# A change to a kernel

A Trainium2 kernel in raw Bass. Each change is traced through the code before it is run; then its result is given, and at the end why.

## The inputs

From the reference program:

~~~python
kernel_name = 'mk_adaln_d1_jaxref_r8_5e7944'
~~~

The reference program's inputs, by name, type and shape:

~~~text
L0_attn_x: float32 [16, 512, 128]
L0_attn_w_qkv: float32 [3072, 128]
L0_attn_w_out: float32 [128, 1024]
L0_ffn_Wqkv: float32 [384, 128]
L0_ffn_bqkv: float32 [384]
L0_ffn_Wo: float32 [128, 128]
L0_ffn_bo: float32 [128]
L0_ffn_g1: float32 [128]
L0_ffn_be1: float32 [128]
L0_ffn_g2: float32 [128]
L0_ffn_be2: float32 [128]
L0_ffn_Wg: float32 [8, 128]
L0_ffn_W1: float32 [8, 128, 512]
L0_ffn_b1: float32 [8, 512]
L0_ffn_W2: float32 [8, 512, 128]
L0_ffn_b2: float32 [8, 128]
L0_c: float32 [16, 128]
L0_wmod: float32 [128, 768]
~~~

## The kernel

This version passes the check below. Parts that the changes do not touch are left out, as marked.

~~~python
from contextlib import ExitStack
import concourse.bass as bass
from concourse import mybir
F32 = mybir.dt.float32
F32R = mybir.dt.float32r
BF = mybir.dt.bfloat16
I32 = mybir.dt.int32
U32 = mybir.dt.uint32
ALU = mybir.AluOpType
ACT = mybir.ActivationFunctionType
AX = mybir.AxisListType
P = 128
NB, T, C = 16, 512, 128
NH, G = 16, 8
NI = NB * G
NT = NB * T // P
NE, DF = 8, 512
NS = NT + NE
RW = 3 * C + 1
STR = NB * T + P
OOB = 1 << 20
EPS = 1e-5
WK, NW = 96, T // 64
class Chain:
    def __init__(self, eng, sem):
        self.eng, self.sem, self.n, self.todo = eng, sem, 0, []
    def add(self, *ops, waits=(), done=None):
        self.todo.append((ops, waits, done))
# ... lines 29 to 42 left out
def rsqrt(ch, y, x, t):
    dve = ch.eng
    ch.add(lambda: dve.tensor_scalar(y.bitcast(I32), x.bitcast(I32), -0.5, 1597463007.0, ALU.mult, ALU.add))
    for _ in range(3):
        ch.add(lambda: dve.tensor_tensor(t, y, y, ALU.mult))
        ch.add(lambda: dve.scalar_tensor_tensor(out=t, in0=x, scalar=-0.5, in1=t, op0=ALU.mult, op1=ALU.mult))
        ch.add(lambda: dve.scalar_tensor_tensor(out=y, in0=t, scalar=1.5, in1=y, op0=ALU.add, op1=ALU.mult))
def each(n, f):
    return [lambda j=j: f(j) for j in range(n)]
def center(ch, n, src, dst, st, mv, rs, waits=(), done=None, out_waits=()):
    dve = ch.eng
    ch.add(*each(n, lambda j: dve.bn_stats(st[:, j, :], src[:, j, :])), waits=waits)
    ch.add(*each(n, lambda j: dve.bn_aggr(mv[:, j, :], st[:, j, :])))
    ch.add(lambda: dve.tensor_scalar(rs[:, 2, :], mv[:, :, 1], EPS, None, ALU.add))
    rsqrt(ch, rs[:, 0, :], rs[:, 2, :], rs[:, 1, :])
    ch.add(*each(n, lambda j: dve.tensor_scalar(dst[:, j, :], src[:, j, :], mv[:, j, 0:1], rs[:, 0, j:j + 1],
                                                ALU.subtract, ALU.mult)), waits=out_waits, done=done)
def program(nc, a, out, debug=None):
    x_d = a["x"].rearrange("(n p) c -> p n c", p=P)
    x1_d = nc.dram_tensor("x1_scratch", [T, NB, C], F32).ap()
    xs_d = nc.dram_tensor("sorted_scratch", [NE * STR + NE * P, RW], F32).ap()
    top = ExitStack()
    with top:
        def sbt(ctx, name, shape, dt=F32):
            return ctx.enter_context(nc.sbuf_tensor(name, shape, dt))
        def sem(name):
            return top.enter_context(nc.semaphore(name))
        banks = [top.enter_context(nc.psum_tensor(f"bank{i}", [P, 512], F32)) for i in range(8)]
        ident = sbt(top, "ident", [P, P])
        identb = sbt(top, "identb", [P, P], BF)
        negib = sbt(top, "negib", [P, P], BF)
        b1t = sbt(top, "b1t", [P, NE * 4])
        modp = sbt(top, "modp", [P, 3 * C])
        s_pre = sem("a_pre")
        p1 = ExitStack()
        mod = sbt(p1, "mod", [P, NB, 3 * C])
        cos = sbt(p1, "cos", [P, T])
        sin = sbt(p1, "sin", [P, T])
        wh = sbt(p1, "wh", [P, 3 * NH * 64], F32R)
        wl = sbt(p1, "wl", [P, 3 * NH * 64], F32R)
        wo = sbt(p1, "wo", [P, G, C])
        msk = sbt(p1, "msk", [P, 2, 4, WK], BF)
        zrow = sbt(p1, "zrow", [P, RW])
        xt = [sbt(p1, f"xt{n}", [P, 4, C]) for n in range(4)]
        hh = sbt(p1, "hh", [P, 4, C])
# ... lines 88 to 96 left out
        ms = sbt(p1, "ms", [NB, 2, 3 * C])
        mg = sbt(p1, "mg", [NB, 2, C])
        selb = sbt(p1, "selb", [NB, P])
# ... lines 100 to 102 left out
        wf3 = sbt(p0, "wf3", [P, 3 * NH * 64])
        wmod = sbt(p0, "wmod", [P, 6 * C])
        mf = sbt(p0, "mf", [P, 960])
# ... lines 106 to 110 left out
        vn = [sbt(p1, f"vn{n}", [P, 512]) for n in range(4)]
        pr = [sbt(p1, f"pr{n}", [P, 2, 4, WK]) for n in range(2)]
        pT = [sbt(p1, f"pT{n}", [WK, 2, T]) for n in range(2)]
        mn = [sbt(p1, f"mn{n}", [P, 2, 4]) for n in range(2)]
        ri = [sbt(p1, f"ri{n}", [P, 8]) for n in range(2)]
        sums = [sbt(p1, f"sums{n}", [P, 8]) for n in range(2)]
        sq = sbt(p1, "sq", [P, C])
        ot = [sbt(p1, f"ot{n}", [P, T]) for n in range(2)]
        x1 = [sbt(p1, f"x1{n}", [P, 4, C]) for n in range(2)]
        s_x = [sem(f"a_x{n}") for n in range(4)]
        s_ct = sem("a_ct")
        s_wm = sem("a_wm")
        s_id = sem("a_id")
        s_wf = [sem(f"a_wf{n}") for n in range(3)]
        s_mf = sem("a_mf")
# ... lines 126 to 133 left out
        s_gt = sem("a_gt")
        s_sel = sem("a_sel")
        s_mb = sem("a_mb")
        s_mev = sem("a_mev")
        s_whi = sem("a_whi")
        s_wlo = sem("a_wlo")
        s_mk = sem("a_mk")
# ... lines 141 to 150 left out
        s_pj = sem("a_pj")
# ... lines 152 to 154 left out
        s_sc = sem("a_sc")
        s_mx = sem("a_mx")
        s_exp = sem("a_exp")
# ... lines 158 to 169 left out
        PJ, SC, TR, OB, ACC = banks[0:2], banks[2:4], banks[4:6], banks[6], banks[7]
        LS, LT, LV, LO, LR = 2, 3, 4, 5, 6
        SLOTS = NI + LR + 1
        plan = [("xn", 0)]
        for s in range(NI):
            plan += [("rope", s, 0), ("rope", s, 1)]
            if s % G == 6 and s // G + 1 < NB:
                plan.append(("xn", s // G + 1))
            plan += [("v", n) for n in ((0, 1) if s == 0 else (s + 1,)) if n < NI]
        pj_use = {w: n for n, w in enumerate(plan)}
        def vd_count(n):
            return (32 if n % 4 == 3 else 48) * (n // 4 + 1)
        with nc.Block() as blk:
            @blk.sync
            def _(sp):
                def x_in(b):
                    sp.dma_start(xt[b % 4][:, :, :], x_d[:, 4 * b:4 * b + 4, :]).then_inc(s_x[b % 4], 16)
                x_in(0)
                sp.dma_start(ct[:, :], a["ct"]).then_inc(s_ct, 16)
                sp.dma_start(wmod[:, :], a["wmod"]).then_inc(s_wm, 16)
                sp.dma_start(ident[:, :], a["ident"]).then_inc(s_id, 16)
                for n in range(3):
                    c = slice(1024 * n, 1024 * n + 1024)
                    sp.dma_start(wf3[:, c], a["wqkv"][:, c]).then_inc(s_wf[n], 16)
                sp.dma_start(cos[:, :], a["cos"]).then_inc(s_cs, 16)
                sp.dma_start(sin[:, :], a["sin"]).then_inc(s_cs, 16)
                sp.dma_start(mf[:, :], a["masks"]).then_inc(s_mf, 16)
                sp.dma_start(wo[:, :, :], a["wo"]).then_inc(s_wo, 16)
                sp.dma_start(b1t[:, :], a["b1"]).then_inc(s_b1, 16)
# ... lines 199 to 238 left out
            def _(pe):
                def bank_of(w):
                    n = pj_use[w]
                    if n >= 2:
                        v = plan[n - 2]
                        if v[0] == "rope":
                            pe.wait_ge(s_rope, 2 * v[1] + v[2] + 1)
                        elif v[0] == "v":
                            pe.wait_ge(s_ve, v[1] + 1)
                        else:
                            pe.wait_ge(s_xl, v[1] + 1)
                    return PJ[n % 2]
                def to_columns(b):
                    dst = bank_of(("xn", b))
                    pe.wait_ge(s_xn, b + 1)
                    for j in range(4):
                        ins = pe.transpose(dst[:, j * P:(j + 1) * P], xn[:, j, :], ident[:, :])
                    ins.then_inc(s_pj, 1)
                def values(n):
                    b, h, j = n // 8, n // 4 % 2, n % 4
                    o = 2048 + 512 * h
                    dst = bank_of(("v", n))
                    x0, x1_ = (t[b % 2][:, j * P:(j + 1) * P] for t in (xh, xl))
                    if n % 8 == 0:
                        pe.wait_ge(s_wlo, 3)
                        pe.wait_ge(s_xl, b + 1)
                    pe.matmul(dst[:, :], x0, wh[:, o:o + 512], start=True, stop=False)
                    pe.matmul(dst[:, :], x0, wl[:, o:o + 512], start=False, stop=False)
                    pe.matmul(dst[:, :], x1_, wh[:, o:o + 512], start=False, stop=True).then_inc(s_pj, 1)
                pe.wait_ge(s_wm, 16)
                pe.wait_ge(s_si, 3)
                for n in range(2):
                    pe.matmul(banks[2 + n][0:NB, 0:384], ctw[:, 2, :], wmod[:, 384 * n:384 * n + 384],
                              start=True, stop=True).then_inc(s_ms, 1)
                pe.wait_ge(s_id, 16)
                pe.wait_ge(s_gt, 7)
                for b in range(NB):
                    if b >= 4:
                        pe.wait_ge(s_mev, b - 3)
                    pe.matmul(banks[4 + b % 4][:, 0:384], ident[0:NB, b:b + 1].to_broadcast([NB, P]), ms[:, 0, :],
                              start=True, stop=True).then_inc(s_mb, 1)
                pe.wait_ge(s_sel, 1)
                pe.wait_ge(s_mev, NB - 3)
                pe.matmul(banks[4][:, 0:384], selb[:, :], ms[:, 1, :], start=True, stop=True).then_inc(s_mb, 1)
                to_columns(0)
                for s in range(SLOTS):
                    if s < NI:
# ... lines 286 to 288 left out
                        for j in range(2):
                            dst = bank_of(("rope", s, j))
                            o = j * NH * 64 + g * P
                            if s == 0:
                                pe.wait_ge(s_wlo, j + 1)
                            pe.matmul(dst[:, :], wh[:, o:o + P], xh[b % 2][:, :], start=True, stop=False)
                            pe.matmul(dst[:, :], wh[:, o:o + P], xl[b % 2][:, :], start=False, stop=False)
                            pe.matmul(dst[:, :], wl[:, o:o + P], xh[b % 2][:, :], start=False, stop=True).then_inc(s_pj, 1)
                    i = s - LO
                    if 0 <= i < NI:
                        b, g = divmod(i, G)
                        pe.wait_ge(s_ot, i + 1)
                        if i == 0:
                            pe.wait_ge(s_wo, 16)
                            pe.wait_ge(s_mev, NB + 1)
                        if g == 0 and b:
                            pe.wait_ge(s_y, b)
                        for j in range(4):
                            ins = pe.matmul(ACC[:, j * P:(j + 1) * P], ot[i % 2][:, j * P:(j + 1) * P], wo[:, g, :],
                                            start=(g == 0 and j == 0), stop=(g == G - 1), skip_group_check=True)
                        ins.then_inc(s_op, 1)
                    i = s - LS
                    if 0 <= i < NI:
                        if i == 0:
                            pe.wait_ge(s_mk, 4)
                        for h in range(2):
                            if i:
                                pe.wait_ge(s_exp, 2 * i - 1 + h)
                            pe.matmul(SC[h][:, 0:4 * WK], identb[:, :], msk[:, h, :, :],
                                      start=True, stop=False, skip_group_check=True)
                        pe.wait_ge(s_add, i + 1)
                        t = qk[i % 2]
                        for p in range(4):
                            for e in range(2):
                                w = 2 * p + e
                                for h in range(2):
                                    r = slice(64 * h, 64 * h + 64)
                                    ins = pe.matmul(SC[h][64 * e:64 * e + 64, p * WK:(p + 1) * WK],
                                                    t[r, 0, 32 + 64 * w:96 + 64 * w], t[r, 1, 64 * w:64 * w + WK],
                                                    start=False, stop=True, skip_group_check=True)
                        ins.then_inc(s_sc, 1)
                    i = s - LV
                    if 0 <= i < NI:
                        half = i // 4
                        if i % 4 == 0:
                            for j in range(4):
                                pe.wait_ge(s_vd[j], vd_count(4 * half + j))
                        if i == 0:
                            pe.wait_ge(s_mev, NB + 1)
                        else:
                            pe.wait_ge(s_ot, i)
                        pe.wait_ge(s_te, 2 * i + 2)
                        for w in range(NW):
# ... lines 342 to 347 left out
                    if s < NI:
                        if s % G == 6 and s // G + 1 < NB:
                            to_columns(s // G + 1)
                        for n in ((0, 1) if s == 0 else (s + 1,)):
                            if n < NI:
                                values(n)
                    i = s - LT
                    if 0 <= i < NI:
                        pe.wait_ge(s_nm, i + 1)
                        if i == 0:
                            pe.wait_ge(s_mev, NB + 1)
                        for h in range(2):
                            if i:
                                pe.wait_ge(s_te, 2 * i - 1 + h)
# ... lines 362 to 365 left out
            def _(dve):
                n = [0]
                def link(ins):
                    n[0] += 1
                    ins.then_inc(s_dv, 1)
                    dve.wait_ge(s_dv, n[0])
                def layer_stats(b):
                    x = xt[b % 4]
                    dve.wait_ge(s_x[b % 4], 16 * (b // 4 + 1))
                    for j in range(4):
                        dve.bn_stats(st[:, j, :], x[:, j, :]).then_inc(s_st, 1)
                    dve.wait_ge(s_st, 8 * b + 4)
                    if b:
                        dve.wait_ge(s_hc, 4 * b)
                    for j in range(4):
                        dve.bn_aggr(mv[:, j, :], st[:, j, :]).then_inc(s_st, 1)
                def x_low(b):
                    dve.wait_ge(s_xh, b + 1)
                    dve.tensor_tensor(xl[b % 2][:, :], PJ[pj_use[("xn", b)] % 2][:, :], xh[b % 2][:, :].bitcast(F32),
                                      ALU.subtract).then_inc(s_xl, 1)
                layer_stats(0)
                dve.wait_ge(s_e, 1)
                dve.tensor_scalar(ctw[:, 0, :], ctw[:, 0, :], 1.0, None, ALU.add).then_inc(s_si, 1)
                dve.wait_ge(s_si, 1)
                dve.reciprocal(ctw[:, 1, :], ctw[:, 0, :]).then_inc(s_si, 1)
                dve.wait_ge(s_si, 2)
                dve.tensor_tensor(ctw[:, 2, :], ct[:, :], ctw[:, 1, :], ALU.mult).then_inc(s_si, 1)
                dve.wait_ge(s_id, 16)
                dve.tensor_copy(selb[:, :].rearrange("p (r b) -> p r b", b=NB),
                                ident[0:NB, 0:NB].unsqueeze(1).to_broadcast([NB, 8, NB])).then_inc(s_sel, 1)
                for k in range(2):
                    dve.wait_ge(s_ms, k + 1)
                    dve.tensor_copy(ms[:, k, :], banks[2 + k][0:NB, 0:384]).then_inc(s_gt, 1)
                sc_, ga_ = ms[:, :, C:2 * C], ms[:, :, 2 * C:3 * C]
                dve.wait_ge(s_gt, 2)
                dve.tensor_scalar(sc_, sc_, 1.0, None, ALU.add).then_inc(s_gt, 1)
                dve.tensor_scalar(mg[:, :, :], ga_, 0.0, 2.0, ALU.is_ge, ALU.mult).then_inc(s_gt, 1)
                dve.wait_ge(s_gt, 4)
                dve.tensor_scalar(mg[:, :, :], mg[:, :, :], -1.0, None, ALU.add).then_inc(s_gt, 1)
                dve.scalar_tensor_tensor(out=ga_, in0=ga_, scalar=-1.0, in1=ga_, op0=ALU.mult, op1=ALU.max)\
                    .then_inc(s_gt, 1)
                dve.wait_ge(s_gt, 6)
                dve.scalar_tensor_tensor(out=ga_, in0=ga_, scalar=0.25, in1=mg[:, :, :], op0=ALU.max, op1=ALU.mult)\
                    .then_inc(s_gt, 1)
                for k in range(2):
                    c = slice(1024 * k, 1024 * k + 1024)
                    dve.wait_ge(s_whi, k + 1)
                    if k == 0:
                        dve.scalar_tensor_tensor(out=wl[:, c], in0=wf3[:, c], scalar=0.125, in1=wh[:, c].bitcast(F32),
                                                 op0=ALU.mult, op1=ALU.subtract).then_inc(s_wlo, 1)
                    else:
                        dve.tensor_tensor(wl[:, c], wf3[:, c], wh[:, c].bitcast(F32), ALU.subtract).then_inc(s_wlo, 1)
                x_low(0)
                c = slice(2048, 3072)
                dve.wait_ge(s_whi, 3)
                dve.tensor_tensor(wl[:, c], wf3[:, c], wh[:, c].bitcast(F32), ALU.subtract).then_inc(s_wlo, 1)
                dve.wait_ge(s_mf, 16)
                dve.tensor_copy(msk[0:64, :, 0, :], mf[0:64, 0:WK].unsqueeze(1).to_broadcast([64, 2, WK]))\
                    .then_inc(s_mk, 1)
                dve.tensor_copy(msk[0:64, :, 1:4, :],
                                mf[0:64, 320:320 + WK].unsqueeze(1).unsqueeze(1).to_broadcast([64, 2, 3, WK]))\
                    .then_inc(s_mk, 1)
                dve.tensor_copy(msk[64:128, :, :, :].rearrange("p h w k -> p (h w) k"),
                                mf[64:128, 384:384 + WK].unsqueeze(1).to_broadcast([64, 8, WK])).then_inc(s_mk, 1)
                dve.tensor_copy(identb[:, :], ident[:, :]).then_inc(s_mk, 1)
                link(dve.tensor_scalar(negib[:, :], ident[:, :], -1.0, None, ALU.mult))
                layer_stats(1)
                for s in range(SLOTS):
                    i = s - LT
                    if 0 <= i < NI:
                        dve.wait_ge(s_exp, 2 * i + 2)
                        if i >= 2:
                            dve.wait_ge(s_nm, i - 1)
                        dve.reciprocal(ri[i % 2][:, :], sums[i % 2][:, :]).then_inc(s_ri, 1)
                    i = s - LR
                    if 0 <= i < NI and i % G == G - 1:
# ... lines 442 to 445 left out
                        dve.tensor_tensor(x1[b % 2][:, :, :], ACC[:, :].rearrange("p (j c) -> p j c", j=4),
                                          mod[:, b:b + 1, 2 * C:].to_broadcast([P, 4, C]), ALU.mult).then_inc(s_y, 1)
                    i = s - LS
                    for j in range(2):
                        if s < NI:
                            u = pj_use[("rope", s, j)]
                            dve.wait_ge(s_pj, u + 1)
                            if s == 0:
                                dve.wait_ge(s_cs, 32)
# ... lines 455 to 457 left out
                            dve.tensor_tensor(mm[s % 2][:, 0, j, :], PJ[u % 2][:, :], cos[:, :], ALU.mult)
                            dve.tensor_tensor(mm[s % 2][:, 1, j, :], PJ[u % 2][:, :], sin[:, :], ALU.mult)\
                                .then_inc(s_rope, 1)
                        if 0 <= i < NI and j == 0:
                            dve.wait_ge(s_sc, i + 1)
                            if i >= 2:
                                dve.wait_ge(s_exp, 2 * i - 2)
                            for h in range(2):
                                dve.tensor_reduce(mn[i % 2][:, h, :], SC[h][:, 0:4 * WK].rearrange("p (w k) -> p w k", w=4),
                                                  AX.X, ALU.max, negate=True).then_inc(s_mx, 1)
                    if s % G == 6 and s // G + 1 < NB:
                        x_low(s // G + 1)
                    if s % G == 7 and s // G + 2 < NB:
                        layer_stats(s // G + 2)
            @blk.gpsimd
            def _(pool):
# ... lines 474 to 476 left out
                def shape(b):
                    md = mod[:, b:b + 1, :]
                    pool.wait_ge(s_st, 8 * b + 8)
                    if b:
                        pool.wait_ge(s_hc, 4 * b)
                    pool.tensor_scalar(lnr[:, :], mv[:, :, 1], EPS, None, ALU.add).then_inc(s_ln, 1)
                    pool.wait_ge(s_ln, 2 * b + 1)
                    pool.tensor_tensor(lnr[:, :], lnr[:, :], nhalf[:, :], ALU.pow).then_inc(s_ln, 1)
# ... lines 485 to 562 left out
            def _(act):
                def squares(b):
                    act.wait_ge(s_hm, 2 * b + 2)
                    if b:
                        act.wait_ge(s_rm, 2 * b - 1)
                    for j in range(4):
                        if b or j:
                            act.wait_ge(s_sq, 4 * b + j)
                        act.activation(sq[:, :], hh[:, j, :], ACT.Square, accum_out=ssq[:, j:j + 1]).then_inc(s_sq, 1)
                def x_high(b):
                    u = pj_use[("xn", b)]
                    act.wait_ge(s_pj, u + 1)
                    if b >= 2:
                        act.wait_ge(s_pj, pj_use[("rope", 8 * (b - 2) + 7, 1)] + 1)
                    act.activation(xh[b % 2][:, :], PJ[u % 2][:, :], ACT.Copy).then_inc(s_xh, 1)
                def mod_out(b):
                    act.wait_ge(s_mb, b + 1)
                    act.activation(mod[:, b, :] if b < NB else modp[:, :], banks[4 + b % 4][:, 0:384], ACT.Copy)\
                        .then_inc(s_mev, 1)
                act.wait_ge(s_ct, 16)
                act.activation(ctw[:, 0, :], ct[:, :], ACT.Exp, scale=-1.0).then_inc(s_e, 1)
                mod_out(0)
                for n in range(2):
                    c = slice(1024 * n, 1024 * n + 1024)
                    act.wait_ge(s_wf[n], 16)
                    act.activation(wh[:, c], wf3[:, c], ACT.Copy, scale=(0.125, 1.0)[n]).then_inc(s_whi, 1)
                squares(0)
                for b in range(1, NB + 1):
                    mod_out(b)
                x_high(0)
                c = slice(2048, 3072)
                act.wait_ge(s_wf[2], 16)
                act.activation(wh[:, c], wf3[:, c], ACT.Copy).then_inc(s_whi, 1)
                for s in range(SLOTS):
                    for h in range(2):
                        i = s - LS
                        if 0 <= i < NI:
                            act.wait_ge(s_mx, 2 * i + h + 1)
                            if i >= 2 and h == 0:
                                act.wait_ge(s_tr, 2 * (i - 2) + 2)
                                act.wait_ge(s_ri, i - 1)
                            if i == 0 and h == 0:
                                act.wait_ge(s_mk, 4)
                            for p in range(4):
                                ins = act.activation(pr[i % 2][:, h, p, :], SC[h][:, p * WK:(p + 1) * WK], ACT.Exp,
                                                     bias=mn[i % 2][:, h, p:p + 1],
                                                     accum_out=sums[i % 2][:, 4 * h + p:4 * h + p + 1])
                            ins.then_inc(s_exp, 1)
                        if h == 0:
                            if s < NI:
                                for n in ((0, 1) if s == 0 else (s + 1,)):
                                    if n < NI:
                                        u = pj_use[("v", n)]
                                        act.wait_ge(s_pj, u + 1)
                                        if n >= 4:
                                            act.wait_ge(s_vd[n % 4], vd_count(n - 4))
                                        else:
                                            act.wait_ge(s_wlo, 3)
                                        act.activation(vn[n % 4][:, :], PJ[u % 2][:, :], ACT.Copy).then_inc(s_ve, 1)
                            i = s - LV
                            if 0 <= i < NI:
                                act.wait_ge(s_pv, i + 1)
                                if i >= 2:
                                    act.wait_ge(s_op, i - 1)
                                act.activation(ot[i % 2][:, :], OB[:, :], ACT.Copy).then_inc(s_ot, 1)
                    i = s - LT
                    if 0 <= i < NI:
                        if i >= 2:
                            act.wait_ge(s_pv, i - 1)
                        for h in range(2):
                            act.wait_ge(s_tr, 2 * i + h + 1)
                            act.activation(pT[i % 2][:, h, :], TR[h][0:WK, :], ACT.Copy).then_inc(s_te, 1)
                    b, r = s // G + 1, s % G
                    if b < NB:
                        if r == 3:
                            squares(b)
                        if r == 6:
                            x_high(b)
        p1.close()
        if debug == 1:
            return
        phase2(nc, a, out, top, sbt, sem, banks, x1_d, xs_d,
               (ident, identb, negib, b1t, modp), debug)
def phase2(nc, a, out, top, sbt, sem, banks, x1_d, xs_d, keep, debug):
    ident, identb, negib, b1t, modp = keep
    NQ = NT // 4
# ... lines 649 to 710 left out
    s_mx = sem("s_fmx")
# ... lines 712 to 722 left out
    RING, SC, OB = banks[0:3], banks[3:6], banks[6:8]
    SLOTS = NQ + 7
    NTT = 4 * NQ
    plan = []
# ... lines 727 to 748 left out
    def ring(w):
        return RING[r_use[w] % 3]
# ... lines 751 to 888 left out
            def evac(w, dst, free=None):
                act.wait_ge(s_r, r_use[w] + 1)
                if free:
                    act.wait_ge(*free)
                act.activation(dst, ring(w)[:, :], ACT.Copy).then_inc(readers[w[0]], 1)
# ... lines 894 to 934 left out
            def link(ins):
                n[0] += 1
                ins.then_inc(s_c2, 1)
                dve.wait_ge(s_c2, n[0])
            ch, ch2, ch3 = Chain(dve, s_cc[0]), Chain(dve, s_cc[1]), Chain(dve, s_c3)
            def first(u):
                center(ch, 4, xq[u % 2], ht[u % 2], st[0], mv[0], rs[0], waits=[(s_xq[u % 2], 16 * (u // 2 + 1))],
                       out_waits=[(s_h2, 2 * (u - 2) + 1)] if u >= 2 else [], done=s_d1)
# ... lines 943 to 956 left out
            def both(k):
                for _ in range(k):
                    ch.run(1)
                    ch2.run(1)
                    ch3.run(1)
            def pick(u):
                l = lg[:, 4 * u:4 * u + 4, :]
                a, b = oh[:, 0], oh[:, 1]
                ch3.add(lambda: dve.tensor_reduce(t1[:, :], l, AX.X, ALU.max), waits=[(s_le, u + 1), (s_sl, u)])
                ch3.add(lambda: dve.tensor_tensor(b, l, t1[:, :].unsqueeze(2).to_broadcast([P, 4, NE]), ALU.is_ge))
                ch3.add(lambda: dve.tensor_tensor(b, b, w8, ALU.mult))
                ch3.add(lambda: dve.tensor_reduce(t1[:, :], b, AX.X, ALU.max))
                ch3.add(lambda: dve.tensor_tensor(a, w8, t1[:, :].unsqueeze(2).to_broadcast([P, 4, NE]), ALU.is_equal))
                ch3.add(lambda: dve.tensor_copy(ohb[:, :, :], a), done=s_oh)
            def place(u):
                a, b = oh[:, 0], oh[:, 1]
                k = ring(("rk", u))[:, 0:5 * NE].rearrange("p (j e) -> p j e", e=NE)
                ch3.add(lambda: dve.tensor_tensor(b, k[:, 0:4, :], carry[:, :].unsqueeze(1).to_broadcast([P, 4, NE]),
                                                  ALU.add), waits=[(s_r, r_use[("rk", u)] + 1)])
                ch3.add(lambda: dve.tensor_tensor(b, b, ebase, ALU.add),
                        lambda: dve.tensor_tensor(carry[:, :], carry[:, :], k[:, 4, :], ALU.add), done=s_rkd)
                ch3.add(lambda: dve.tensor_tensor(b, b, a, ALU.mult), waits=[(s_rkd, u + 1)])
                ch3.add(lambda: dve.tensor_reduce(t1[:, :], b, AX.X, ALU.add))
                ch3.add(lambda: dve.tensor_copy(slot[:, 4 * u:4 * u + 4], t1[:, :]), done=s_sl)
# ... lines 981 to 1044 left out
    sm = sbt(p3, "sm", [P, 5, NE])
# ... lines 1046 to 1054 left out
    NX, NF = NT // 4, 4
# ... lines 1056 to 1079 left out
    TY, HB, MB = banks[0:2], banks[2:4], banks[4:8]
    NQX = NS // 4
# ... lines 1082 to 1102 left out
        def _(pool):
            pool.memset(pad[:, :], 0.0).then_inc(s_pz, 1)
            pool.wait_ge(s_pz, 1)
            pool.memset(pad[:, RW - 1:RW].bitcast(I32), OOB).then_inc(s_pz, 1)
            for q in range(NQX):
                pool.wait_ge(s_zx, q + 1)
                for k in range(4):
                    pool.indirect_dma_start(out=out[:, :], out_offset=bass.IndirectOffsetOnAxis(
                        ap=xs[q % NX][:, k, 3 * C:RW].bitcast(U32), axis=0), in_=ox[q % 2][:, k, :], in_offset=None,
                        bounds_check=NB * T - 1, oob_is_err=False).then_inc(s_fin[q % NF], 16)
            for h in range(NF):
                pool.wait_ge(s_fin[h], 64 * len(range(h, NQX, NF)))
# ... lines 1115 to 1117 left out
            def turn(r):
                q, k = divmod(r, 2)
                pe.wait_ge(s_xs[q % NX], 64 * (q // NX + 1))
                if r >= 2:
                    pe.wait_ge(s_yl, r - 1)
                for h in range(2):
                    ins = pe.transpose(TY[r % 2][:, h * P:(h + 1) * P], xs[q % NX][:, 2 * k + h, 0:C], ident[:, :])
                ins.then_inc(s_ty, 1)
            def up(t, e):
                r, h = divmod(t, 2)
                pe.wait_ge(s_yl, r + 1)
                if t >= 2:
                    pe.wait_ge(s_hx, t - 1)
                y0, y1 = (y[r % 2][:, h * P:(h + 1) * P] for y in (yh, yl))
                for c in range(4):
                    o = HB[t % 2][:, c * P:(c + 1) * P]
                    pe.matmul(o, w1h[:, bass.ds(e * DF + c * P, P)], y0, start=True, stop=False)
                    pe.matmul(o, w1h[:, bass.ds(e * DF + c * P, P)], y1, start=False, stop=False)
                    ins = pe.matmul(o, w1l[:, bass.ds(e * DF + c * P, P)], y0, start=False, stop=True)
                ins.then_inc(s_hm, 1)
            def down(t, e):
                q, k = divmod(t, 4)
                pe.wait_ge(s_hx, t + 1)
                if t >= 4:
                    pe.wait_ge(s_b2, t - 3)
                for c in range(4):
                    ins = pe.matmul(MB[k][:, 0:C], hx[t % 3][:, c, :],
                                    w2f[:, bass.ds(e * DF + c * C, C)], start=(c == 0), stop=(c == 3))
                ins.then_inc(s_m2, 1)
# ... lines 1147 to 1167 left out
            def high(r):
                act.wait_ge(s_ty, r + 1)
                if r >= 2:
                    act.wait_ge(s_hm, 2 * (r - 1))
                act.activation(yh[r % 2][:, :], TY[r % 2][:, 0:2 * P], ACT.Copy).then_inc(s_yh, 1)
# ... lines 1173 to 1187 left out
            def link(ins):
                n[0] += 1
                ins.then_inc(s_rt, 1)
                dve.wait_ge(s_rt, n[0])
# ... lines 1192 to 1212 left out
            def low(r):
                dve.wait_ge(s_yh, r + 1)
                if r >= 2:
                    dve.wait_ge(s_hm, 2 * (r - 1))
                dve.tensor_tensor(yl[r % 2][:, :], TY[r % 2][:, 0:2 * P], yh[r % 2][:, :], ALU.subtract)\
                    .then_inc(s_yl, 1)
# ... lines 1219 to 1251 left out
def _tables():
# ... lines 1253 to 1267 left out
    blk = np.tile(blk, (1, 4)).astype(np.float32)
    tri = (np.arange(P)[:, None] < np.arange(P)[None, :]).astype(np.float32)
    con = np.concatenate([np.tile(8.0 - np.arange(NE, dtype=np.float32), (P, 4)),
                          np.tile(float(STR) * np.arange(NE, dtype=np.float32), (P, 4)),
# ... lines 1272 to 1294 left out
def kernel(**inputs):
# ... lines 1296 to 1302 left out
    args = {k: nc.dram_tensor(f"in_{k}", v.shape, _mybir.dt.from_np(v.dtype), kind="ExternalInput").ap()
            for k, v in data.items()}
    out = nc.dram_tensor("out_0", (NB * T, C), _mybir.dt.float32, kind="ExternalOutput").ap()
# ... lines 1306 to 1309 left out
~~~

## The check

Each version is built for the chip and then run in the instruction-level simulator with its race detector on. The run must end, and the outputs must be finite and agree with the reference within bounds. A version can fail by a data race, a semaphore race, a deadlock, NaN or inf, wrong values, a read of memory that it has not written, or a refusal by the build. The simulator fills memory that was never written with NaN and refuses most reads of bytes that still belong to an earlier tile.

## Change 1, to the kernel above

~~~diff
--- before.py
+++ after.py
@@ -81,7 +81,7 @@
         wh = sbt(p1, "wh", [P, 3 * NH * 64], F32R)
         wl = sbt(p1, "wl", [P, 3 * NH * 64], F32R)
         wo = sbt(p1, "wo", [P, G, C])
-        msk = sbt(p1, "msk", [P, 2, 4, WK], BF)
+        msk = sbt(p1, "msk", [P, 2, WK])
         zrow = sbt(p1, "zrow", [P, RW])
         xt = [sbt(p1, f"xt{n}", [P, 4, C]) for n in range(4)]
         hh = sbt(p1, "hh", [P, 4, C])
@@ -111,6 +111,7 @@
         vn = [sbt(p1, f"vn{n}", [P, 512]) for n in range(4)]
         pr = [sbt(p1, f"pr{n}", [P, 2, 4, WK]) for n in range(2)]
         pT = [sbt(p1, f"pT{n}", [WK, 2, T]) for n in range(2)]
+        ms_ = [sbt(p1, f"sm{n}", [P, 2, 4, WK]) for n in range(2)]
         mn = [sbt(p1, f"mn{n}", [P, 2, 4]) for n in range(2)]
         ri = [sbt(p1, f"ri{n}", [P, 8]) for n in range(2)]
         sums = [sbt(p1, f"sums{n}", [P, 8]) for n in range(2)]
@@ -119,7 +120,7 @@
         x1 = [sbt(p1, f"x1{n}", [P, 4, C]) for n in range(2)]
         s_x = [sem(f"a_x{n}") for n in range(4)]
         s_ct = sem("a_ct")
-        s_wm = sem("a_wm")
+        s_wm = [sem("a_wm0"), sem("a_wm1")]
         s_id = sem("a_id")
         s_wf = [sem(f"a_wf{n}") for n in range(3)]
         s_mf = sem("a_mf")
@@ -175,6 +176,8 @@
             plan += [("rope", s, 0), ("rope", s, 1)]
             if s % G == 6 and s // G + 1 < NB:
                 plan.append(("xn", s // G + 1))
+            if s % G == 3 and s // G + 2 <= NB:
+                plan.append(("mod", s // G + 2))
             plan += [("v", n) for n in ((0, 1) if s == 0 else (s + 1,)) if n < NI]
         pj_use = {w: n for n, w in enumerate(plan)}
         def vd_count(n):
@@ -186,8 +189,11 @@
                     sp.dma_start(xt[b % 4][:, :, :], x_d[:, 4 * b:4 * b + 4, :]).then_inc(s_x[b % 4], 16)
                 x_in(0)
                 sp.dma_start(ct[:, :], a["ct"]).then_inc(s_ct, 16)
-                sp.dma_start(wmod[:, :], a["wmod"]).then_inc(s_wm, 16)
-                sp.dma_start(ident[:, :], a["ident"]).then_inc(s_id, 16)
+                for n in range(2):
+                    c = slice(384 * n, 384 * n + 384)
+                    sp.dma_start(wmod[:, c], a["wmod"][:, c]).then_inc(s_wm[n], 16)
+                    if n == 0:
+                        sp.dma_start(ident[:, :], a["ident"]).then_inc(s_id, 16)
                 for n in range(3):
                     c = slice(1024 * n, 1024 * n + 1024)
                     sp.dma_start(wf3[:, c], a["wqkv"][:, c]).then_inc(s_wf[n], 16)
@@ -245,6 +251,8 @@
                             pe.wait_ge(s_rope, 2 * v[1] + v[2] + 1)
                         elif v[0] == "v":
                             pe.wait_ge(s_ve, v[1] + 1)
+                        elif v[0] == "mod":
+                            pe.wait_ge(s_mev, v[1] + 1)
                         else:
                             pe.wait_ge(s_xl, v[1] + 1)
                     return PJ[n % 2]
@@ -254,6 +262,13 @@
                     for j in range(4):
                         ins = pe.transpose(dst[:, j * P:(j + 1) * P], xn[:, j, :], ident[:, :])
                     ins.then_inc(s_pj, 1)
+                def spread(b, dst):
+                    row = ident[0:NB, b:b + 1].to_broadcast([NB, P]) if b < NB else selb[:, :]
+                    if b == NB:
+                        pe.wait_ge(s_sel, 1)
+                        pe.wait_ge(s_gt, 12)
+                    pe.matmul(dst[:, 0:384], row, ms[:, b // NB, :], start=True, stop=True)\
+                        .then_inc(s_mb if b < 2 else s_pj, 1)
                 def values(n):
                     b, h, j = n // 8, n // 4 % 2, n % 4
                     o = 2048 + 512 * h
@@ -265,21 +280,15 @@
                     pe.matmul(dst[:, :], x0, wh[:, o:o + 512], start=True, stop=False)
                     pe.matmul(dst[:, :], x0, wl[:, o:o + 512], start=False, stop=False)
                     pe.matmul(dst[:, :], x1_, wh[:, o:o + 512], start=False, stop=True).then_inc(s_pj, 1)
-                pe.wait_ge(s_wm, 16)
                 pe.wait_ge(s_si, 3)
                 for n in range(2):
+                    pe.wait_ge(s_wm[n], 16)
                     pe.matmul(banks[2 + n][0:NB, 0:384], ctw[:, 2, :], wmod[:, 384 * n:384 * n + 384],
                               start=True, stop=True).then_inc(s_ms, 1)
                 pe.wait_ge(s_id, 16)
-                pe.wait_ge(s_gt, 7)
-                for b in range(NB):
-                    if b >= 4:
-                        pe.wait_ge(s_mev, b - 3)
-                    pe.matmul(banks[4 + b % 4][:, 0:384], ident[0:NB, b:b + 1].to_broadcast([NB, P]), ms[:, 0, :],
-                              start=True, stop=True).then_inc(s_mb, 1)
-                pe.wait_ge(s_sel, 1)
-                pe.wait_ge(s_mev, NB - 3)
-                pe.matmul(banks[4][:, 0:384], selb[:, :], ms[:, 1, :], start=True, stop=True).then_inc(s_mb, 1)
+                for b in range(2):
+                    pe.wait_ge(s_gt, 6)
+                    spread(b, banks[4 + b])
                 to_columns(0)
                 for s in range(SLOTS):
                     if s < NI:
@@ -300,7 +309,6 @@
                         pe.wait_ge(s_ot, i + 1)
                         if i == 0:
                             pe.wait_ge(s_wo, 16)
-                            pe.wait_ge(s_mev, NB + 1)
                         if g == 0 and b:
                             pe.wait_ge(s_y, b)
                         for j in range(4):
@@ -309,13 +317,8 @@
                         ins.then_inc(s_op, 1)
                     i = s - LS
                     if 0 <= i < NI:
-                        if i == 0:
-                            pe.wait_ge(s_mk, 4)
-                        for h in range(2):
-                            if i:
-                                pe.wait_ge(s_exp, 2 * i - 1 + h)
-                            pe.matmul(SC[h][:, 0:4 * WK], identb[:, :], msk[:, h, :, :],
-                                      start=True, stop=False, skip_group_check=True)
+                        if i:
+                            pe.wait_ge(s_mx, 2 * i)
                         pe.wait_ge(s_add, i + 1)
                         t = qk[i % 2]
                         for p in range(4):
@@ -325,7 +328,7 @@
                                     r = slice(64 * h, 64 * h + 64)
                                     ins = pe.matmul(SC[h][64 * e:64 * e + 64, p * WK:(p + 1) * WK],
                                                     t[r, 0, 32 + 64 * w:96 + 64 * w], t[r, 1, 64 * w:64 * w + WK],
-                                                    start=False, stop=True, skip_group_check=True)
+                                                    start=True, stop=True, skip_group_check=True)
                         ins.then_inc(s_sc, 1)
                     i = s - LV
                     if 0 <= i < NI:
@@ -333,9 +336,7 @@
                         if i % 4 == 0:
                             for j in range(4):
                                 pe.wait_ge(s_vd[j], vd_count(4 * half + j))
-                        if i == 0:
-                            pe.wait_ge(s_mev, NB + 1)
-                        else:
+                        if i:
                             pe.wait_ge(s_ot, i)
                         pe.wait_ge(s_te, 2 * i + 2)
                         for w in range(NW):
@@ -348,6 +349,8 @@
                     if s < NI:
                         if s % G == 6 and s // G + 1 < NB:
                             to_columns(s // G + 1)
+                        if s % G == 3 and s // G + 2 <= NB:
+                            spread(s // G + 2, bank_of(("mod", s // G + 2)))
                         for n in ((0, 1) if s == 0 else (s + 1,)):
                             if n < NI:
                                 values(n)
@@ -355,7 +358,7 @@
                     if 0 <= i < NI:
                         pe.wait_ge(s_nm, i + 1)
                         if i == 0:
-                            pe.wait_ge(s_mev, NB + 1)
+                            pe.wait_ge(s_mev, 2)
                         for h in range(2):
                             if i:
                                 pe.wait_ge(s_te, 2 * i - 1 + h)
@@ -393,40 +396,36 @@
                 dve.wait_ge(s_id, 16)
                 dve.tensor_copy(selb[:, :].rearrange("p (r b) -> p r b", b=NB),
                                 ident[0:NB, 0:NB].unsqueeze(1).to_broadcast([NB, 8, NB])).then_inc(s_sel, 1)
-                for k in range(2):
+                def gates(k):
+                    sc_, ga_ = ms[:, k, C:2 * C], ms[:, k, 2 * C:3 * C]
                     dve.wait_ge(s_ms, k + 1)
                     dve.tensor_copy(ms[:, k, :], banks[2 + k][0:NB, 0:384]).then_inc(s_gt, 1)
-                sc_, ga_ = ms[:, :, C:2 * C], ms[:, :, 2 * C:3 * C]
-                dve.wait_ge(s_gt, 2)
-                dve.tensor_scalar(sc_, sc_, 1.0, None, ALU.add).then_inc(s_gt, 1)
-                dve.tensor_scalar(mg[:, :, :], ga_, 0.0, 2.0, ALU.is_ge, ALU.mult).then_inc(s_gt, 1)
-                dve.wait_ge(s_gt, 4)
-                dve.tensor_scalar(mg[:, :, :], mg[:, :, :], -1.0, None, ALU.add).then_inc(s_gt, 1)
-                dve.scalar_tensor_tensor(out=ga_, in0=ga_, scalar=-1.0, in1=ga_, op0=ALU.mult, op1=ALU.max)\
-                    .then_inc(s_gt, 1)
-                dve.wait_ge(s_gt, 6)
-                dve.scalar_tensor_tensor(out=ga_, in0=ga_, scalar=0.25, in1=mg[:, :, :], op0=ALU.max, op1=ALU.mult)\
-                    .then_inc(s_gt, 1)
-                for k in range(2):
+                    dve.wait_ge(s_gt, 6 * k + 1)
+                    dve.tensor_scalar(sc_, sc_, 1.0, None, ALU.add).then_inc(s_gt, 1)
+                    dve.tensor_scalar(mg[:, k, :], ga_, 0.0, 2.0, ALU.is_ge, ALU.mult).then_inc(s_gt, 1)
+                    dve.wait_ge(s_gt, 6 * k + 3)
+                    dve.tensor_scalar(mg[:, k, :], mg[:, k, :], -1.0, None, ALU.add).then_inc(s_gt, 1)
+                    dve.scalar_tensor_tensor(out=ga_, in0=ga_, scalar=-1.0, in1=ga_, op0=ALU.mult, op1=ALU.max)\
+                        .then_inc(s_gt, 1)
+                    dve.wait_ge(s_gt, 6 * k + 5)
+                    dve.scalar_tensor_tensor(out=ga_, in0=ga_, scalar=0.25, in1=mg[:, k, :], op0=ALU.max, op1=ALU.mult)\
+                        .then_inc(s_gt, 1)
+                gates(0)
+                for k in range(3):
                     c = slice(1024 * k, 1024 * k + 1024)
                     dve.wait_ge(s_whi, k + 1)
                     if k == 0:
-                        dve.scalar_tensor_tensor(out=wl[:, c], in0=wf3[:, c], scalar=0.125, in1=wh[:, c].bitcast(F32),
+                        dve.scalar_tensor_tensor(out=wl[:, c], in0=wf3[:, c], scalar=-0.125, in1=wh[:, c].bitcast(F32),
                                                  op0=ALU.mult, op1=ALU.subtract).then_inc(s_wlo, 1)
                     else:
                         dve.tensor_tensor(wl[:, c], wf3[:, c], wh[:, c].bitcast(F32), ALU.subtract).then_inc(s_wlo, 1)
+                gates(1)
                 x_low(0)
-                c = slice(2048, 3072)
-                dve.wait_ge(s_whi, 3)
-                dve.tensor_tensor(wl[:, c], wf3[:, c], wh[:, c].bitcast(F32), ALU.subtract).then_inc(s_wlo, 1)
                 dve.wait_ge(s_mf, 16)
-                dve.tensor_copy(msk[0:64, :, 0, :], mf[0:64, 0:WK].unsqueeze(1).to_broadcast([64, 2, WK]))\
-                    .then_inc(s_mk, 1)
-                dve.tensor_copy(msk[0:64, :, 1:4, :],
-                                mf[0:64, 320:320 + WK].unsqueeze(1).unsqueeze(1).to_broadcast([64, 2, 3, WK]))\
-                    .then_inc(s_mk, 1)
-                dve.tensor_copy(msk[64:128, :, :, :].rearrange("p h w k -> p (h w) k"),
-                                mf[64:128, 384:384 + WK].unsqueeze(1).to_broadcast([64, 8, WK])).then_inc(s_mk, 1)
+                dve.tensor_scalar(msk[0:64, 0, :], mf[0:64, 0:WK], -1.0, None, ALU.mult).then_inc(s_mk, 1)
+                dve.tensor_scalar(msk[0:64, 1, :], mf[0:64, 320:320 + WK], -1.0, None, ALU.mult).then_inc(s_mk, 1)
+                dve.tensor_scalar(msk[64:128, :, :], mf[64:128, 384:384 + WK].unsqueeze(1).to_broadcast([64, 2, WK]),
+                                  -1.0, None, ALU.mult).then_inc(s_mk, 1)
                 dve.tensor_copy(identb[:, :], ident[:, :]).then_inc(s_mk, 1)
                 link(dve.tensor_scalar(negib[:, :], ident[:, :], -1.0, None, ALU.mult))
                 layer_stats(1)
@@ -458,13 +457,18 @@
                             dve.tensor_tensor(mm[s % 2][:, 0, j, :], PJ[u % 2][:, :], cos[:, :], ALU.mult)
                             dve.tensor_tensor(mm[s % 2][:, 1, j, :], PJ[u % 2][:, :], sin[:, :], ALU.mult)\
                                 .then_inc(s_rope, 1)
-                        if 0 <= i < NI and j == 0:
-                            dve.wait_ge(s_sc, i + 1)
-                            if i >= 2:
-                                dve.wait_ge(s_exp, 2 * i - 2)
-                            for h in range(2):
-                                dve.tensor_reduce(mn[i % 2][:, h, :], SC[h][:, 0:4 * WK].rearrange("p (w k) -> p w k", w=4),
-                                                  AX.X, ALU.max, negate=True).then_inc(s_mx, 1)
+                    if 0 <= i < NI:
+                        dve.wait_ge(s_sc, i + 1)
+                        if i == 0:
+                            dve.wait_ge(s_mk, 3)
+                        if i >= 2:
+                            dve.wait_ge(s_exp, 2 * i - 2)
+                        for h in range(2):
+                            for p in range(4):
+                                ins = dve.tensor_tensor_reduce(ms_[i % 2][:, h, p, :], SC[h][:, p * WK:(p + 1) * WK],
+                                                               msk[:, min(p, 1), :], 1.0, 3.0e38, ALU.add, ALU.min,
+                                                               mn[i % 2][:, h, p:p + 1])
+                            ins.then_inc(s_mx, 1)
                     if s % G == 6 and s // G + 1 < NB:
                         x_low(s // G + 1)
                     if s % G == 7 and s // G + 2 < NB:
@@ -576,23 +580,22 @@
                         act.wait_ge(s_pj, pj_use[("rope", 8 * (b - 2) + 7, 1)] + 1)
                     act.activation(xh[b % 2][:, :], PJ[u % 2][:, :], ACT.Copy).then_inc(s_xh, 1)
                 def mod_out(b):
-                    act.wait_ge(s_mb, b + 1)
-                    act.activation(mod[:, b, :] if b < NB else modp[:, :], banks[4 + b % 4][:, 0:384], ACT.Copy)\
-                        .then_inc(s_mev, 1)
+                    bank = banks[4 + b] if b < 2 else PJ[pj_use[("mod", b)] % 2]
+                    if b < 2:
+                        act.wait_ge(s_mb, b + 1)
+                    else:
+                        act.wait_ge(s_pj, pj_use[("mod", b)] + 1)
+                    act.activation(mod[:, b, :] if b < NB else modp[:, :], bank[:, 0:384], ACT.Copy).then_inc(s_mev, 1)
                 act.wait_ge(s_ct, 16)
                 act.activation(ctw[:, 0, :], ct[:, :], ACT.Exp, scale=-1.0).then_inc(s_e, 1)
                 mod_out(0)
-                for n in range(2):
+                for n in range(3):
                     c = slice(1024 * n, 1024 * n + 1024)
                     act.wait_ge(s_wf[n], 16)
-                    act.activation(wh[:, c], wf3[:, c], ACT.Copy, scale=(0.125, 1.0)[n]).then_inc(s_whi, 1)
+                    act.activation(wh[:, c], wf3[:, c], ACT.Copy, scale=(-0.125, 1.0, 1.0)[n]).then_inc(s_whi, 1)
                 squares(0)
-                for b in range(1, NB + 1):
-                    mod_out(b)
+                mod_out(1)
                 x_high(0)
-                c = slice(2048, 3072)
-                act.wait_ge(s_wf[2], 16)
-                act.activation(wh[:, c], wf3[:, c], ACT.Copy).then_inc(s_whi, 1)
                 for s in range(SLOTS):
                     for h in range(2):
                         i = s - LS
@@ -601,14 +604,16 @@
                             if i >= 2 and h == 0:
                                 act.wait_ge(s_tr, 2 * (i - 2) + 2)
                                 act.wait_ge(s_ri, i - 1)
-                            if i == 0 and h == 0:
-                                act.wait_ge(s_mk, 4)
                             for p in range(4):
-                                ins = act.activation(pr[i % 2][:, h, p, :], SC[h][:, p * WK:(p + 1) * WK], ACT.Exp,
-                                                     bias=mn[i % 2][:, h, p:p + 1],
+                                ins = act.activation(pr[i % 2][:, h, p, :], ms_[i % 2][:, h, p, :], ACT.Exp,
+                                                     scale=-1.0, bias=mn[i % 2][:, h, p:p + 1],
                                                      accum_out=sums[i % 2][:, 4 * h + p:4 * h + p + 1])
                             ins.then_inc(s_exp, 1)
                         if h == 0:
+                            if s % G == 6 and s // G + 1 < NB:
+                                x_high(s // G + 1)
+                            if s % G == 3 and s // G + 2 <= NB:
+                                mod_out(s // G + 2)
                             if s < NI:
                                 for n in ((0, 1) if s == 0 else (s + 1,)):
                                     if n < NI:
@@ -636,8 +641,6 @@
                     if b < NB:
                         if r == 3:
                             squares(b)
-                        if r == 6:
-                            x_high(b)
         p1.close()
         if debug == 1:
             return
~~~

### Trace

1. Hunks in order.
- `msk` becomes F32 [P,2,96].
- New `ms_`, two tiles of [P,2,4,96] F32, named `sm0` and `sm1`.
- `s_wm` becomes two semaphores, and wmod is loaded in two 384-column halves.
- `plan` gains ("mod", 2..16) entries.
- `bank_of` gains an `s_mev` wait.
- `spread` replaces the 17 up-front matmuls: two go to banks 4 and 5, the rest to PJ.
- PE drops the mask matmuls and several `s_mev`/`s_mk` waits. Scores wait on `s_mx` and use start=True.
- DVE: `gates(k)` per half, a negated q-weight low part, the mask copy negated, and `tensor_tensor_reduce` after both ropes.
- ACT: `mod_out` from PJ, scale -0.125, Exp from `ms_` with scale -1, and an earlier `x_high`.

2. Algebra. `wh` columns 0..1023 are scaled by -0.125, and `wl` is wf3*(-0.125) - wh, so high plus low is -0.125*w. The rope is linear, and only j=0 (o from 0) uses those columns. SC therefore holds -score. `msk` holds -mask, so `ms_` = -(score+mask). Its minimum, seeded at 3.0e38, is -max. Exp(-1*ms_ + mn) gives exp(score+mask-max), the same function as before. Rounding to F32R is symmetric in sign.

3. Does the smaller mask cover the same cells? The old layout had partitions 0:64 with w=0 from mf 0:96, w=1..3 from mf 320:416, and 64:128 all from 384:480. The new one has index 0 from 0:96, index 1 from 320:416, and both from 384:480 on the upper half. `min(p, 1)` selects 0,1,1,1. Same cells, now without BF rounding.

4. Are SC data complete with start=True? For each h, the eight (p,e) blocks write partitions 64e..64e+63 and columns 96p..96p+95, covering 128 x 384. The Trainium skill's PSUM page says `first_mm` clears bits over the bank and written quadrants, not data. No block accumulates, so a later clear harms nothing. The two row halves h go to different banks, as the same page requires of row tiles.

5. SC reuse. PE now waits `s_mx` at 2*i. Two increments per i come from DVE, on the p=3 instruction of each h. At i=1 the wait is 2, at i=127 it is 254: both reductions of i-1 are done. ACT no longer reads SC, so dropping `s_exp` loses no reader. ScalarE and VectorE queues are strict FIFO, so the p=3 increment follows p=0..2.

6. First SC use against the set-up reads of banks 2 and 3. `gates(k)` copies bank 2+k and DVE waits `s_gt` 1 and 7 itself. Ropes come later on DVE, and PE's scores at slot 2 wait `s_add` 1, built on roped data. The unseen pool line for `s_add` is a middle link; the rope output `mm` has no other visible consumer.

7. `s_gt` counts. gates(0): copy 1, two ops to 3, two to 5, last to 6; waits 1,3,5. gates(1): 7, 9, 11, 12; waits 7, 9, 11. `spread` waits 6 for row set 0 and 12 for b=16, plus `s_sel`. gates(1) writes only ms[:,1,:] and mg[:,1,:], disjoint from what PE reads in ms[:,0,:].

8. Plan order. At s=3 the list is rope(3,0), rope(3,1), mod 2, v 4; PE issues ropes, then `spread(2, ...)`, then `values(4)`. At s=6 it is xn 1 then v 7, and no s meets both conditions. s=115 gives mod 16; s=123 would give 17 and is excluded in both places. `s_pj` rises in plan order since `spread` with b>=2 increments it, and b<2 increments `s_mb`, which reaches 2. Reader waits `pj_use[...] + 1` stay exact.

9. PJ bank reuse around mod. mod 2 takes rope(3,0)'s bank after `s_rope` 7. v 4 takes rope(3,1)'s after `s_rope` 8. rope(4,0) takes mod 2's bank and waits `s_mev` 3, which ACT raises in slot 3 as its third `mod_out`. The last, mod 16, is awaited as `s_mev` 17 by rope(116,0).

10. Deadlock in steady state? ACT slot s: Exp h=0 needs `s_mx` from DVE slot s, which needs PE ropes and scores of slot s. PE reaches them using `s_ve` and `s_ot` from ACT slot s-1. `mod_out` then needs `spread` of slot s, which precedes `values(s+1)`, on which ACT's same position already depended. The moved `x_high` needs `to_columns`, also before `values` in the same slot. DVE's `x_low` follows its reductions, so ACT's h=0 Exp is never behind it. DVE now meets rope j=1 before the scores; PE issues it before them too. No cycle.

11. Prelude cycle? PE: `s_si` 3, ms matmuls, `s_gt` 6, spreads 0 and 1. DVE gates(0) needs `s_ms` 1; ACT `mod_out(0)` needs `s_mb` 1, then makes wh 0..2, which DVE's three wl steps need; gates(1) needs `s_ms` 2, already issued. ACT `squares(0)` needs pool and not gates(1). `x_low(0)` needs `s_xh` 1 after `mod_out(1)`. The chain ends.

12. Removed `s_mev` waits of NB+1. They protected banks 4..7. Only banks 4 and 5 now receive modulation, and TR's first write waits `s_mev` 2. OB and ACC (6, 7) have no earlier occupant. Visible reads of `mod` by DVE come after `s_op` traffic, many slots after `mod_out`. For b=15, `mod` is made in slot 107 and read after slot 127. The waits of pool's `shape` on `s_mev` are left out; shape(0) must run before `mod_out(1)`, so it cannot wait for all 17.

13. Memory aliasing. wf3, wmod and mf belong to p0, separate from p1, and the tiles from vn on may lie over them; the closing lines are left out. Laid from wf3's start: wf3 0-12288, wmod to 15360, mf to 19200. If vn came first there, vn would cover 0-8192, pr to 14336, pT to 22528, `ms_` to 28672. vn's first writes wait `s_wlo` 3. pr's first write lost its ACT wait on `s_mk` 4; does something replace it? DVE waits `s_mk` 3 before the first reduction, and `s_mx` follows it, after all wf3 and mf reads and after `s_ms` 2. pT comes later still. `ms_` lies beyond those three, and its DVE write is behind the same waits.

14. `ms_` and `mn` reuse: DVE waits `s_exp` 2*i-2, that is both Exps of i-2. ACT waits `s_mx` 2*i+h+1 before reading. First read follows first write. identb's only visible phase 1 reader is removed.

15. Operands. `tensor_tensor_reduce` takes one PSUM input and one SBUF F32 input, legal by the PSUM page's limit of one PSUM tensor. Its positional order (scale 1.0, seed 3.0e38, add, min, accumulator) fits; the Trainium skill does not say what the builder accepts. Space grows by 6144-768 bytes; the printed tiles leave ample room.

16. Weighing: no fault was found. The riskiest access is the Exp reading `ms_` and overwriting pr's old area, closed by `dve.wait_ge(s_mk, 3)` and `act.wait_ge(s_mx, 2 * i + h + 1)`. The remaining doubt is the new reduction's builder semantics and pool's unseen waits. The forecast is a pass.

Verdict before the run: it passes the check (chance of passing: 82 in 100).

### Result

The version passed the check. It also gave the right result on a Trainium2 chip.

## Why change 1 passed

A near version deadlocked:

~~~text
DeadlockException: Deadlock detected!
simulate(): machine quiescent with 14 timeline(s) still parked — deadlock:
  Core 0: DVE waits for PE, PE waits for DVE.
  Core 0: DVE is stuck at I-10321 (TensorTensor, kernel.py:456): a_pj (Sem138) is 38 and must be >= 39. PE I-2149 (Matmult, kernel.py:281) would add 1, but comes 2 instructions after I-2147, where PE is stuck; 361 more instructions would add to it.
  Core 0: PE is stuck at I-2147 (Matmult, kernel.py:279): a_rope (Sem139) is 23 and must be >= 24. DVE I-10322 (TensorTensor, kernel.py:457) would add 1, but comes 1 instruction after I-10321, where DVE is stuck; 232 more instructions would add to it.
[cut]
~~~

From that version to this one:

~~~diff
--- before.py
+++ after.py
@@ -268,5 +268,6 @@
                         pe.wait_ge(s_sel, 1)
                         pe.wait_ge(s_gt, 12)
-                    pe.matmul(dst[:, 0:384], row, ms[:, b // NB, :], start=True, stop=True).then_inc(s_mb, 1)
+                    pe.matmul(dst[:, 0:384], row, ms[:, b // NB, :], start=True, stop=True)\
+                        .then_inc(s_mb if b < 2 else s_pj, 1)
                 def values(n):
                     b, h, j = n // 8, n // 4 % 2, n % 4
@@ -581,5 +582,8 @@
                 def mod_out(b):
                     bank = banks[4 + b] if b < 2 else PJ[pj_use[("mod", b)] % 2]
-                    act.wait_ge(s_mb, b + 1)
+                    if b < 2:
+                        act.wait_ge(s_mb, b + 1)
+                    else:
+                        act.wait_ge(s_pj, pj_use[("mod", b)] + 1)
                     act.activation(mod[:, b, :] if b < NB else modp[:, :], bank[:, 0:384], ACT.Copy).then_inc(s_mev, 1)
                 act.wait_ge(s_ct, 16)
~~~

The riskiest place is the PJ ring's count. Every first reader of a use waits `pj_use[...] + 1` on `s_pj` (`x_low` follows `x_high` through `s_xh`), so each plan entry must raise `s_pj` exactly once. The new ("mod", b) entries do so through `.then_inc(s_mb if b < 2 else s_pj, 1)`, and `mod_out` waits on the same index.

The near version raised `s_mb` for them. With ("xn", 0) at index 0, mod 2 is use 13, rope(11,1) is 38, mod 3 is 39 and v 12 is 40. After rope(11,1) is written, 39 uses have been issued but one did not count, so a_pj is 38 where DVE needs 39. Mod 3 adds nothing. The third matmul of `values(12)` would add 1, but `bank_of` first waits a_rope for 2*11+1+1 = 24, which DVE raises only after reading rope(11,1). That is the printed pair, 38 against 39 and 23 against 24.

In slot 4 the missing count was harmless: v 5 waited only for rope(4,0) and so could supply it. Slot 11 is where a second uncounted entry stands between rope(11,1) and the next use that counts, v 12. The totals agree: 256 ropes, 16 xn and 128 v give 400 = 38+1+361. The rule, one increment per plan entry, comes from the code, and the message confirms it.

The trace in hindsight. The forecast was right. Step 8 decided it: `s_pj` rises in plan order, mod entries included; step 9 adds the bank waits, and its 7, 8, 3 and 17 recount correctly. Step 8 did not work out what a missed increment would do. Step 13's overlay of wf3 by the later tiles is a guess over left-out closing lines; step 6's `s_add` link, step 12's pool waits and step 15's "ample room" also rest on left-out lines. The result settles that the build accepts `tensor_tensor_reduce` with these operands, that the space fits, and that the min with seed 3.0e38 gives values within bounds.

To carry over. When a new kind of use is added to a ring whose readers wait for plan index + 1, check that its producer increments the ring's own semaphore once and its reader waits on it. Count past the second new entry, since one missing increment can stay hidden while the next use supplies it.
